# A change to a kernel

A Trainium2 kernel in Tile for eight cores. Each change is traced through the code before it is run; then its result is given, and at the end why.

## The reference

~~~python
import numpy as np
import jax
import jax.numpy as jnp
def _softmax(x, axis=-1):
    return jax.nn.softmax(x, axis=axis)
def _gelu(x):
    return jax.nn.gelu(x, approximate=True)
def _silu(x):
    return jax.nn.silu(x)
def _sigmoid(x):
    return jax.nn.sigmoid(x)
def _layernorm(x, axis=-1, eps=1e-05):
    m = jnp.mean(x, axis=axis, keepdims=True)
    v = jnp.var(x, axis=axis, keepdims=True)
    return (x - m) / jnp.sqrt(v + eps)
def _scatter_add(tgt, idx, src, axis=0):
    return tgt.at[idx].add(src)
def _segment_sum(src, seg, n):
    return jax.ops.segment_sum(src, seg, n)
kernel_name = 'mk_cond_seq_d2_seqx_r4_c5be8f'
def setup_float32(seed: int=0):
    np.random.seed(seed)
    _w = jnp.asarray
    def _rec_inputs():
        import jax
        import jax.numpy as jnp
        _rk = jax.random.key(0)
        x = -0.0003929 + 0.9999 * jax.random.normal(jax.random.fold_in(_rk, 1), (64, 64, 256), jnp.float32)
        _lenS = 64 - jax.random.randint(jax.random.fold_in(_rk, 7), (64,), 0, max(1, 64 // 4) + 1, jnp.int32)
        _lenS2 = 64 - jax.random.randint(jax.random.fold_in(_rk, 8), (64,), 0, max(1, 64 // 4) + 1, jnp.int32)
        cond_256 = -0.0209273 + 1.04763 * jax.random.normal(jax.random.fold_in(_rk, 11), (64, 64), jnp.float32)
        return (x, cond_256)
    x, cond_256 = _rec_inputs()
    def _L0_cond_setup():
        import jax, jax.numpy as jnp
        import numpy as np
        EPS = 1e-06
        def act_quant(x):
            scale = 127.0 / jnp.clip(jnp.max(jnp.abs(x), axis=-1, keepdims=True), 1e-05, None)
            return jnp.clip(jnp.round(x * scale), -128.0, 127.0) / scale
        def weight_quant(w):
            scale = 1.0 / jnp.clip(jnp.mean(jnp.abs(w)), 1e-05, None)
            return jnp.clip(jnp.round(w * scale), -1.0, 1.0) / scale
        key = jax.random.key(0)
        k0, k1, k2, k3, k4 = jax.random.split(key, 5)
        B, S, D, FF, C = (4, 1024, 256, 1024, 64)
        return {'x': jax.random.normal(k0, (B, S, D), jnp.float32), 'cond': jax.random.normal(k1, (B, C), jnp.float32), 'norm_w': jax.random.normal(k2, (D, C), jnp.float32) * 0.02, 'up_w': jax.random.normal(k3, (2 * FF, D), jnp.float32) * 0.02, 'down_w': jax.random.normal(k4, (D, FF), jnp.float32) * 0.02}
    _L0_cond_all = _L0_cond_setup()
    _L0_cond_in = {k: v for k, v in _L0_cond_all.items() if k in ('norm_w', 'up_w', 'down_w')}
    del _L0_cond_all
    def _L1_cond_setup():
        import jax, jax.numpy as jnp
        import numpy as np
        DIM = 256
        BN = 128
        H = 64
        DELTA_SCALE = 0.1
        key = jax.random.key(0)
        ks = jax.random.split(key, 10)
        B, L = (16, 512)
        def init(k, shape, fan_in):
            bound = 1.0 / np.sqrt(fan_in)
            return jax.random.uniform(k, shape, jnp.float32, -bound, bound)
        return {'x': jax.random.normal(ks[0], (B, L, DIM), jnp.float32), 'h_lang': jax.random.normal(ks[1], (B, H), jnp.float32), 'Wd': init(ks[2], (BN, DIM), DIM), 'bd': init(ks[3], (BN,), DIM), 'Wu': init(ks[4], (DIM, BN), BN), 'bu': init(ks[5], (DIM,), BN), 'Wdd': init(ks[6], (BN * DIM, H), H), 'bdd': init(ks[7], (BN * DIM,), H), 'Wdu': init(ks[8], (DIM * BN, H), H), 'bdu': init(ks[9], (DIM * BN,), H)}
    _L1_cond_all = _L1_cond_setup()
    _L1_cond_in = {k: v for k, v in _L1_cond_all.items() if k in ('Wd', 'bd', 'Wu', 'bu', 'Wdd', 'bdd', 'Wdu', 'bdu')}
    del _L1_cond_all
    return {'x': x, 'cond_256': cond_256, 'L0_cond_norm_w': _L0_cond_in['norm_w'], 'L0_cond_up_w': _L0_cond_in['up_w'], 'L0_cond_down_w': _L0_cond_in['down_w'], 'L1_cond_Wd': _L1_cond_in['Wd'], 'L1_cond_bd': _L1_cond_in['bd'], 'L1_cond_Wu': _L1_cond_in['Wu'], 'L1_cond_bu': _L1_cond_in['bu'], 'L1_cond_Wdd': _L1_cond_in['Wdd'], 'L1_cond_bdd': _L1_cond_in['bdd'], 'L1_cond_Wdu': _L1_cond_in['Wdu'], 'L1_cond_bdu': _L1_cond_in['bdu']}
def reference_float32(x, cond_256, L0_cond_norm_w, L0_cond_up_w, L0_cond_down_w, L1_cond_Wd, L1_cond_bd, L1_cond_Wu, L1_cond_bu, L1_cond_Wdd, L1_cond_bdd, L1_cond_Wdu, L1_cond_bdu):
    import jax
    import jax.numpy as jnp
    def _L0_cond_ref(x, cond, norm_w, up_w, down_w):
        import jax, jax.numpy as jnp
        import numpy as np
        EPS = 1e-06
        def act_quant(x):
            scale = 127.0 / jnp.clip(jnp.max(jnp.abs(x), axis=-1, keepdims=True), 1e-05, None)
            return jnp.clip(jnp.round(x * scale), -128.0, 127.0) / scale
        def weight_quant(w):
            scale = 1.0 / jnp.clip(jnp.mean(jnp.abs(w)), 1e-05, None)
            return jnp.clip(jnp.round(w * scale), -1.0, 1.0) / scale
        scale = cond @ norm_w.T + 1.0
        ms = jnp.mean(x * x, axis=-1, keepdims=True)
        h = x * (scale[:, None, :] * jax.lax.rsqrt(ms + EPS))
        u = h @ up_w.T
        val, gate = jnp.split(u, 2, axis=-1)
        h = val * jax.nn.gelu(gate, approximate=False)
        hq = h + jax.lax.stop_gradient(act_quant(h) - h)
        wq = down_w + jax.lax.stop_gradient(weight_quant(down_w) - down_w)
        y = hq @ wq.T
        return y + x
    def _L1_cond_ref(x, h_lang, Wd, bd, Wu, bu, Wdd, bdd, Wdu, bdu):
        import jax, jax.numpy as jnp
        import numpy as np
        DIM = 256
        BN = 128
        H = 64
        DELTA_SCALE = 0.1
        B, L, D = x.shape
        dWd = ((h_lang @ Wdd.T + bdd) * DELTA_SCALE).reshape(B, BN, D)
        dWu = ((h_lang @ Wdu.T + bdu) * DELTA_SCALE).reshape(B, D, BN)
        Wd_b = Wd + dWd
        Wu_b = Wu + dWu
        down = jax.nn.relu(jnp.einsum('bld,bnd->bln', x, Wd_b) + bd)
        up = jnp.einsum('bln,bdn->bld', down, Wu_b) + bu
        return x + up
    x = _L0_cond_ref(x, cond_256, L0_cond_norm_w, L0_cond_up_w, L0_cond_down_w)
    x = _L1_cond_ref(x, cond_256, L1_cond_Wd, L1_cond_bd, L1_cond_Wu, L1_cond_bu, L1_cond_Wdd, L1_cond_bdd, L1_cond_Wdu, L1_cond_bdu)
    return x
_drawn_inputs = setup_float32
def setup_float32(seed=0):
    import zlib
    import numpy as np
    out = dict(_drawn_inputs(seed))
    spreads = {}
    factors = {'L0_cond_norm_w': 8.0, 'L1_cond_bd': 3.165}
    for name, (base, spread) in spreads.items():
        noise = np.random.default_rng([zlib.crc32(name.encode()), seed]).standard_normal(out[name].shape)
        drawn = base * np.exp(spread * noise) if base else spread * noise
        out[name] = jnp.asarray(drawn.astype(out[name].dtype))
    for name, factor in factors.items():
        out[name] = (out[name] * factor).astype(out[name].dtype)
    return out
def setup_inputs():
    return {k: jnp.asarray(v).astype(jnp.bfloat16) for k, v in setup_float32(0).items()}
def reference(**inputs):
    out = reference_float32(**{k: v.astype(jnp.float32) for k, v in inputs.items()})
    return jax.tree.map(lambda v: v.astype(jnp.bfloat16), out)
~~~

## The kernel

This version passes the check below. Lines that stand in the diff are not repeated here, as marked.

~~~python
import concourse.bass as bass
import concourse.tile as tile
from concourse import mybir
from concourse.masks import make_identity
AF = mybir.ActivationFunctionType
ALU = mybir.AluOpType
AX = mybir.AxisListType
BF = mybir.dt.bfloat16
F16 = mybir.dt.float16
F32 = mybir.dt.float32
ALL = ("core_a", "core_b", "hbm")
GROUPS = [list(range(8))]
# ... lines 13 to 18 stand in the diff
        "L1_cond_bdd": (ALL,),
        "L1_cond_Wdu": (ALL, None),
        "L1_cond_bdu": (ALL,),
    }
def kernel(tc: tile.TileContext, ins: dict, outs: list) -> None:
    nc = tc.nc
    x = ins["x"]
    cond = ins["cond_256"]
    norm_w = ins["L0_cond_norm_w"]
    up_w = ins["L0_cond_up_w"]
    down_w = ins["L0_cond_down_w"]
    Wd, bd = ins["L1_cond_Wd"], ins["L1_cond_bd"]
    Wu, bu = ins["L1_cond_Wu"], ins["L1_cond_bu"]
    Wdd, bdd = ins["L1_cond_Wdd"], ins["L1_cond_bdd"]
    Wdu, bdu = ins["L1_cond_Wdu"], ins["L1_cond_bdu"]
    out = outs[0]
    with (
        tc.sbuf_pool(name="const", bufs=1) as cp,
# ... lines 37 to 79 stand in the diff
        nc.vector.tensor_copy(out=idh[:], in_=idb[:])
        BD = cp.tile([128, 2, 64], BF, name="BD")
        nc.vector.memset(BD[:], 0.0)
        BDo = cp.tile([128, 2, 8], BF, name="BDo")
        nc.vector.memset(BDo[:], 0.0)
        ones = cp.tile([128, 128], F32, name="ones")
        nc.vector.memset(ones[:], 1.0)
        mhalf = cp.tile([128, 4], F32, name="mhalf")
        nc.gpsimd.memset(mhalf[:], -0.5)
# ... lines 89 to 285 stand in the diff
~~~

## The check

Each version is built for the chip and then run in the instruction-level simulator with its race detector on. The run must end, and the outputs must be finite and agree with the reference within bounds. A version can fail by a data race, a semaphore race, a deadlock, NaN or inf, wrong values, a read of memory that it has not written, or a refusal by the build. The simulator fills memory that was never written with NaN and refuses most reads of bytes that still belong to an earlier tile. Tile gives a tile its slot at its first write; tiles of one tag take their slots in the order in which the code first writes them, while other ready work may be reordered; a deadlock over slots is found when the kernel is built.

## Change 1, to the kernel above

~~~diff
--- before.py
+++ after.py
@@ -13,6 +13,8 @@
 def input_shard_spec():
     return {
         "x": (ALL, None, None),
+        "L0_cond_up_w": (ALL, None),
+        "L0_cond_down_w": (None, ALL),
         "L1_cond_Wd": (ALL, None),
         "L1_cond_Wu": (ALL, None),
         "L1_cond_Wdd": (ALL, None),
@@ -37,43 +39,48 @@
         tc.sbuf_pool(name="work", bufs=2) as wp,
         tc.psum_pool(name="ps", bufs=2) as pp,
     ):
+        upS = cp.tile([128, 514], BF, name="upS")
+        upT = cp.tile([128, 8, 514], BF, name="upT")
+        dnS = cp.tile([128, 256], BF, name="dnS")
+        wdT = cp.tile([128, 8, 256], BF, name="wdT")
+        gsrc = [cp.tile([128, 8, 256], BF, name=f"gsrc{w}") for w in range(2)]
+        grecv = [cp.tile([128, 8, 256], BF, name=f"grecv{w}") for w in range(2)]
+        fin = [cp.tile([128, 256], BF, name=f"fin{t}") for t in range(4)]
+        every = [cp.tile([128, 8, 256], BF, name=f"every{t}") for t in range(4)]
+        up_sb = cp.tile([128, 2, 256], BF, name="up_sb")
+        nc.sync.dma_start(out=up_sb[:], in_=up_w[:, :].rearrange("(j p) d -> p j d", p=128))
+        dn_sb = cp.tile([128, 2, 128], BF, name="dn_sb")
+        nc.scalar.dma_start(out=dn_sb[:], in_=down_w[:, :].rearrange("(t p) f -> p t f", p=128))
+        cond2 = cp.tile([64, 2, 64], BF, name="cond2")
+        nc.sync.dma_start(out=cond2[:], in_=cond[:, :].rearrange("b (o h) -> b o h", o=1).broadcast_to([64, 2, 64]))
+        wdd = cp.tile([128, 32, 64], BF, name="wdd")
+        nc.sync.dma_start(out=wdd[:], in_=Wdd[:, :].rearrange("(p j) h -> p j h", j=32))
         x_sb = cp.tile([128, 4, 256], BF, name="x_sb")
         nc.sync.dma_start(out=x_sb[:], in_=x[:, :, :].rearrange("b s d -> (b s) d").rearrange("(t p) d -> p t d", p=128))
-        cond2 = cp.tile([64, 2, 64], BF, name="cond2")
-        for j in range(2):
-            nc.scalar.dma_start(out=cond2[:, j, :], in_=cond[:, :])
-        pid = nc.gpsimd.partition_id()
+        nw = cp.tile([128, 2, 64], BF, name="nw")
+        nc.scalar.dma_start(out=nw[:], in_=norm_w[:, :].rearrange("(t p) h -> p t h", p=128))
+        pid = nc.scalar.partition_id()
         cown = cp.tile([8, 2, 64], BF, name="cown")
-        for j in range(2):
-            nc.gpsimd.dma_start(out=cown[:, j, :], in_=cond[bass.ds(pid * 8, 8), :])
-        wdd = cp.tile([128, 16, 2, 64], BF, name="wdd")
-        nc.sync.dma_start(out=wdd[:], in_=Wdd[:, :].rearrange("(n t p) h -> p n t h", n=16, t=2))
+        nc.scalar.dma_start(out=cown[:], in_=cond[bass.ds(pid * 8, 8), :].rearrange("b (o h) -> b o h", o=1).broadcast_to([8, 2, 64]))
         wdu = cp.tile([128, 32, 64], BF, name="wdu")
         nc.sync.dma_start(out=wdu[:], in_=Wdu[:, :].rearrange("(d p) h -> p d h", p=128))
-        nw = cp.tile([128, 2, 64], BF, name="nw")
-        nc.scalar.dma_start(out=nw[:], in_=norm_w[:, :].rearrange("(t p) h -> p t h", p=128))
         wd_n = cp.tile([16, 256], BF, name="wd_n")
-        nc.scalar.dma_start(out=wd_n[:], in_=Wd[:, :])
+        nc.gpsimd.dma_start(out=wd_n[:], in_=Wd[:, :])
         bdd_n = cp.tile([16, 256], BF, name="bdd_n")
-        nc.scalar.dma_start(out=bdd_n[:], in_=bdd[:].rearrange("(n d) -> n d", d=256))
+        nc.gpsimd.dma_start(out=bdd_n[:], in_=bdd[:].rearrange("(n d) -> n d", d=256))
         wu_n = cp.tile([32, 128], BF, name="wu_n")
-        nc.scalar.dma_start(out=wu_n[:], in_=Wu[:, :])
+        nc.gpsimd.dma_start(out=wu_n[:], in_=Wu[:, :])
         bdu_n = cp.tile([32, 128], BF, name="bdu_n")
-        nc.scalar.dma_start(out=bdu_n[:], in_=bdu[:].rearrange("(d n) -> d n", n=128))
-        up_sb = cp.tile([128, 16, 256], BF, name="up_sb")
-        for q in range(4):
-            nc.sync.dma_start(
-                out=up_sb[:, q * 4:(q + 1) * 4, :],
-                in_=up_w[q * 512:(q + 1) * 512, :].rearrange("(j p) d -> p j d", p=128),
-            )
-        dn_sb = cp.tile([128, 2, 1024], BF, name="dn_sb")
-        nc.sync.dma_start(out=dn_sb[:], in_=down_w[:, :].rearrange("(t p) f -> p t f", p=128))
+        nc.gpsimd.dma_start(out=bdu_n[:], in_=bdu[:].rearrange("(d n) -> d n", n=128))
         bd_sb = cp.tile([128, 1], BF, name="bd_sb")
-        nc.scalar.dma_start(out=bd_sb[:], in_=bd[:].rearrange("(p o) -> p o", o=1))
+        nc.gpsimd.dma_start(out=bd_sb[:], in_=bd[:].rearrange("(p o) -> p o", o=1))
         bu_sb = cp.tile([128, 256], BF, name="bu_sb")
-        nc.scalar.dma_start(out=bu_sb[:], in_=bu[:].rearrange("(o d) -> o d", o=1).broadcast_to([128, 256]))
+        nc.gpsimd.dma_start(out=bu_sb[:], in_=bu[:].rearrange("(o d) -> o d", o=1).broadcast_to([128, 256]))
         idb = cp.tile([128, 128], BF, name="idb")
         make_identity(nc, idb[:])
+        warm = cp.tile([128, 8], F32, name="warm")
+        nc.vector.memset(warm[:], 0.0)
+        nc.scalar.activation(out=warm[:], in_=warm[:], func=AF.Gelu)
         idf = cp.tile([128, 128], F32, name="idf")
         nc.vector.tensor_copy(out=idf[:], in_=idb[:])
         idh = cp.tile([128, 128], F16, name="idh")
@@ -89,197 +96,197 @@
         dTp = [cp.tile([128, 2, 128], BF, name=f"dTp{i}") for i in range(2)]
         for i in range(2):
             nc.gpsimd.memset(dTp[i][:], 0.0)
-        ss = cp.tile([128, 4], F32, name="ss")
-        for t in range(4):
-            junk = wp.tile([128, 256], BF, name="junk")
-            nc.scalar.activation(out=junk[:], in_=x_sb[:, t, :], func=AF.Square, accum_out=ss[:, t:t + 1])
-        ms = cp.tile([128, 4], F32, name="ms")
-        nc.vector.tensor_scalar(out=ms[:], in0=ss[:], scalar1=1.0 / 256, scalar2=1e-6, op0=ALU.mult, op1=ALU.add)
-        r = cp.tile([128, 4], F32, name="r")
-        nc.gpsimd.tensor_tensor(out=r[:], in0=ms[:], in1=mhalf[:], op=ALU.pow)
-        ctp = pp.tile([128, 64], BF, name="ctp", tag="tr")
-        nc.tensor.transpose(ctp[:], cond2[:].rearrange("b j h -> b (j h)"), idb[:64, :64])
-        nc.vector.tensor_scalar(out=BD[0:64, 0, :], in0=ctp[0:64, :], scalar1=0.1, scalar2=None, op0=ALU.mult)
-        nc.vector.tensor_scalar(out=BD[64:128, 1, :], in0=ctp[64:128, :], scalar1=0.1, scalar2=None, op0=ALU.mult)
-        base_n = cp.tile([16, 256], F32, name="base_n")
-        nc.vector.scalar_tensor_tensor(out=base_n[:], in0=bdd_n[:], scalar=0.1, in1=wd_n[:], op0=ALU.mult, op1=ALU.add)
-        bpd = pp.tile([128, 2, 16], F32, name="bpd", tag="mm")
-        for dt in range(2):
-            nc.tensor.transpose(bpd[:, dt, :], base_n[:, dt * 128:(dt + 1) * 128], idf[:16, :16])
-        base_d = cp.tile([128, 16, 2], F32, name="base_d")
-        nc.vector.tensor_copy(out=base_d[:], in_=bpd[:].rearrange("p t n -> p n t"))
-        base_un = cp.tile([32, 128], F32, name="base_un")
-        nc.vector.scalar_tensor_tensor(out=base_un[:], in0=bdu_n[:], scalar=0.1, in1=wu_n[:], op0=ALU.mult, op1=ALU.add)
-        bpu = pp.tile([128, 32], F32, name="bpu", tag="mm")
-        nc.tensor.transpose(bpu[:], base_un[:], idf[:32, :32])
-        base_u = cp.tile([128, 32], F32, name="base_u")
-        nc.vector.tensor_copy(out=base_u[:], in_=bpu[:])
-        gsrc = [cp.tile([128, 8, 32 * 8], BF, name=f"gsrc{w}") for w in range(2)]
-        grecv = [cp.tile([128, 8, 32 * 8], BF, name=f"grecv{w}") for w in range(2)]
-        for w in range(2):
-            src = wdd[:].rearrange("p n t h -> p n (t h)") if w == 0 else wdu[:].rearrange("p (e s) h -> p e (s h)", s=2)
-            base = base_d[:].rearrange("p n t -> p (n t)") if w == 0 else base_u[:]
-            for g in range(2):
-                tp = pp.tile([128, 8, 128], BF, name="tp", tag="tr")
-                for i in range(8):
-                    nc.tensor.transpose(tp[:, i, :], src[:, g * 8 + i, :], idb[:])
-                wT = wp.tile([128, 8, 128], BF, name="wT")
-                if g == 0:
-                    nc.vector.tensor_copy(out=wT[:], in_=tp[:])
-                else:
-                    nc.scalar.copy(out=wT[:], in_=tp[:])
-                for m in range(2):
+        with tc.collective(
+            replica_groups=GROUPS, sems=8,
+            shared_outs=[upT[:], wdT[:], grecv[0][:], grecv[1][:]] + [e[:] for e in every],
+        ) as cc:
+            asum = cp.tile([128, 1], F32, name="asum")
+            junk2 = cp.tile([128, 256], BF, name="junk2")
+            nc.scalar.activation(out=junk2[:], in_=dn_sb[:].rearrange("p t f -> p (t f)"), func=AF.Abs, accum_out=asum[:])
+            nc.scalar.copy(out=upS[:, 512:514].bitcast(F32), in_=asum[:])
+            tpu = pp.tile([128, 2, 256], BF, name="tpu", tag="tr")
+            for dt in range(2):
+                for j in range(2):
+                    nc.tensor.transpose(tpu[:, dt, j * 128:(j + 1) * 128], up_sb[:, j, dt * 128:(dt + 1) * 128], idb[:])
+            nc.vector.tensor_copy(out=upS[:, 0:512], in_=tpu[:].rearrange("p t f -> p (t f)"))
+            cc.remote_dma_broadcast_einops(upT[:], upS[:], remote_sem=cc.sems[0], repeat="R p f -> S p R f")
+            cc.wait_inc(cc.sems[0], 16, acquire=[upT[:]])
+            tpd = pp.tile([128, 256], BF, name="tpd", tag="tr")
+            for dt in range(2):
+                nc.tensor.transpose(tpd[:, dt * 128:(dt + 1) * 128], dn_sb[:, dt, :], idb[:])
+            dnT = cp.tile([128, 256], BF, name="dnT")
+            nc.vector.tensor_copy(out=dnT[:], in_=tpd[:])
+            ctp = pp.tile([128, 64], BF, name="ctp", tag="tr")
+            nc.tensor.transpose(ctp[:], cond2[:].rearrange("b j h -> b (j h)"), idb[:64, :64])
+            nc.vector.tensor_scalar(out=BD[0:64, 0, :], in0=ctp[0:64, :], scalar1=0.1, scalar2=None, op0=ALU.mult)
+            nc.vector.tensor_scalar(out=BD[64:128, 1, :], in0=ctp[64:128, :], scalar1=0.1, scalar2=None, op0=ALU.mult)
+            base_n = cp.tile([16, 256], F32, name="base_n")
+            nc.vector.scalar_tensor_tensor(out=base_n[:], in0=bdd_n[:], scalar=0.1, in1=wd_n[:], op0=ALU.mult, op1=ALU.add)
+            base_nv = base_n[:].rearrange("n (p t) -> n t p", t=2)
+            bpd = pp.tile([128, 2, 16], F32, name="bpd", tag="mm")
+            for t in range(2):
+                nc.tensor.transpose(bpd[:, t, :], base_nv[:, t, :], idf[:16, :16])
+            base_d = cp.tile([128, 16, 2], F32, name="base_d")
+            nc.vector.tensor_copy(out=base_d[:], in_=bpd[:].rearrange("p t n -> p n t"))
+            base_un = cp.tile([32, 128], F32, name="base_un")
+            nc.vector.scalar_tensor_tensor(out=base_un[:], in0=bdu_n[:], scalar=0.1, in1=wu_n[:], op0=ALU.mult, op1=ALU.add)
+            bpu = pp.tile([128, 32], F32, name="bpu", tag="mm")
+            nc.tensor.transpose(bpu[:], base_un[:], idf[:32, :32])
+            base_u = cp.tile([128, 32], F32, name="base_u")
+            nc.vector.tensor_copy(out=base_u[:], in_=bpu[:])
+            bases = [base_d[:].rearrange("p n t -> p (n t)"), base_u[:]]
+            def gen(w):
+                wT = cp.tile([128, 2048], BF, name=f"wT{w}")
+                src = wdd if w == 0 else wdu
+                for g in range(2):
+                    tp = pp.tile([128, 8, 128], BF, name="tp", tag="tr")
+                    for i in range(8):
+                        e = g * 8 + i
+                        nc.tensor.transpose(tp[:, i, :], src[:, 2 * e:2 * e + 2, :].rearrange("p s h -> p (s h)"), idb[:])
+                    if w == 0:
+                        nc.scalar.copy(out=wT[:].rearrange("q (p j) -> q j p", j=16)[:, g * 8:(g + 1) * 8, :], in_=tp[:])
+                    else:
+                        nc.scalar.copy(out=wT[:, g * 1024:(g + 1) * 1024], in_=tp[:].rearrange("q i p -> q (i p)"))
+                for m in range(4):
                     mp = pp.tile([128, 4, 2, 64], F32, name="mp", tag="mm")
                     for i in range(4):
-                        nc.tensor.matmul(mp[:, i, :, :].rearrange("p s b -> p (s b)"), lhsT=wT[:, m * 4 + i, :], rhs=BD[:].rearrange("p s b -> p (s b)"), start=True, stop=True)
-                    k0 = g * 16 + m * 8
+                        e = m * 4 + i
+                        nc.tensor.matmul(mp[:, i, :, :].rearrange("p s b -> p (s b)"), lhsT=wT[:, e * 128:(e + 1) * 128], rhs=BD[:].rearrange("p s b -> p (s b)"), start=True, stop=True)
+                    k0 = m * 8
                     if w == 0:
-                        o4 = gsrc[0][:].rearrange("p s (n b t) -> p n t s b", b=8, t=2)
-                        for i in range(4):
-                            n = g * 8 + m * 4 + i
-                            nc.vector.tensor_tensor(
-                                out=o4[:, n], in0=mp[:, i, :, :].rearrange("p t (s b) -> p t s b", b=8),
-                                in1=base[:, 2 * n:2 * n + 2].rearrange("p (t s b) -> p t s b", s=1, b=1).broadcast_to([128, 2, 8, 8]),
-                                op=ALU.add)
+                        o4 = gsrc[0][:].rearrange("p s (k b) -> p k s b", b=8)[:, k0:k0 + 8]
                     else:
-                        nc.vector.tensor_tensor(
-                            out=gsrc[1][:].rearrange("p s (b k) -> p k s b", k=32)[:, k0:k0 + 8],
-                            in0=mp[:].rearrange("p i t (s b) -> p (i t) s b", b=8),
-                            in1=base[:, k0:k0 + 8].rearrange("p (k s b) -> p k s b", s=1, b=1).broadcast_to([128, 8, 8, 8]),
-                            op=ALU.add)
-        with tc.collective(replica_groups=GROUPS, shared_outs=[g_[:] for g_ in grecv], sems=2) as cc:
-            for w in range(2):
-                cc.remote_dma_broadcast_einops(grecv[w][:], gsrc[w][:], remote_sem=cc.sems[w], rearrange="R p S f -> S p R f")
-            for w in range(2):
-                cc.wait_inc(cc.sems[w], 16, acquire=[grecv[w][:]])
-        cop = pp.tile([128, 8], BF, name="cop", tag="tr")
-        nc.tensor.transpose(cop[:], cown[:].rearrange("b j h -> b (j h)"), idb[:8, :8])
-        nc.vector.tensor_copy(out=BDo[0:64, 0, :], in_=cop[0:64, :])
-        nc.vector.tensor_copy(out=BDo[64:128, 1, :], in_=cop[64:128, :])
-        nwp = pp.tile([128, 128], BF, name="nwp", tag="tr")
-        nc.tensor.transpose(nwp[:], nw[:].rearrange("p t h -> p (t h)"), idb[:])
-        nwT = cp.tile([128, 128], BF, name="nwT")
-        nc.vector.tensor_copy(out=nwT[:], in_=nwp[:])
-        scp = pp.tile([128, 2, 8], F32, name="scp", tag="mm")
-        nc.tensor.matmul(scp[:].rearrange("p t b -> p (t b)"), lhsT=nwT[:], rhs=BDo[:].rearrange("p t b -> p (t b)"), start=True, stop=True)
-        sc = cp.tile([128, 2, 8], F32, name="sc")
-        nc.vector.tensor_scalar(out=sc[:], in0=scp[:], scalar1=1.0, scalar2=None, op0=ALU.add)
-        hT = cp.tile([128, 2, 512], BF, name="hT")
-        for tt in range(2):
-            xp = pp.tile([128, 2, 4, 64], BF, name="xp", tag="tr")
-            for dt in range(2):
-                for u in range(2):
-                    nc.tensor.transpose(xp[:, dt, 2 * u:2 * u + 2, :].rearrange("p b s -> p (b s)"), x_sb[:, tt * 2 + u, dt * 128:(dt + 1) * 128], idb[:])
-            for dt in range(2):
-                nc.vector.tensor_tensor(
-                    out=hT[:, dt, tt * 256:(tt + 1) * 256].rearrange("p (b s) -> p b s", b=4),
-                    in0=xp[:, dt, :, :],
-                    in1=sc[:, dt, tt * 4:(tt + 1) * 4].rearrange("p (b o) -> p b o", o=1).broadcast_to([128, 4, 64]),
-                    op=ALU.mult)
-        upT = cp.tile([128, 2, 2048], BF, name="upT")
-        for q in (2, 0, 3, 1):
-            tp = pp.tile([128, 2, 512], BF, name="tpu", tag="tr")
-            for dt in range(2):
-                for j in range(4):
-                    nc.tensor.transpose(tp[:, dt, j * 128:(j + 1) * 128], up_sb[:, q * 4 + j, dt * 128:(dt + 1) * 128], idb[:])
-            nc.vector.tensor_copy(out=upT[:, :, q * 512:(q + 1) * 512], in_=tp[:])
-        asum = cp.tile([128, 1], F32, name="asum")
-        junk2 = cp.tile([128, 2048], BF, name="junk2")
-        dnf = dn_sb[:].rearrange("p t f -> p (t f)")
-        nc.scalar.activation(out=junk2[:], in_=dnf, func=AF.Abs, accum_out=asum[:])
-        smp = pp.tile([128, 1], F32, name="smp", tag="mm")
-        nc.tensor.matmul(smp[:], lhsT=ones[:], rhs=asum[:], start=True, stop=True)
-        mw = cp.tile([128, 1], F32, name="mw")
-        nc.vector.tensor_scalar(out=mw[:], in0=smp[:], scalar1=1.0 / (256 * 1024), scalar2=1e-5, op0=ALU.mult, op1=ALU.max)
-        sw = cp.tile([128, 1], F32, name="sw")
-        nc.vector.reciprocal(out=sw[:], in_=mw[:])
-        tq = cp.tile([128, 2048], BF, name="tq")
-        nc.vector.tensor_scalar(out=tq[:], in0=dnf, scalar1=sw[:], scalar2=192.0, op0=ALU.mult, op1=ALU.add)
-        tq2 = cp.tile([128, 2, 1024], BF, name="tq2")
-        nc.vector.tensor_scalar(out=tq2[:].rearrange("p t f -> p (t f)"), in0=tq[:], scalar1=193.0, scalar2=191.0, op0=ALU.min, op1=ALU.max)
-        wdT = cp.tile([128, 8, 256], BF, name="wdT")
-        for g in range(2):
-            tp = pp.tile([128, 4, 256], BF, name="tpd", tag="tr")
-            for j in range(4):
+                        o4 = gsrc[1][:].rearrange("p s (b k) -> p k s b", k=32)[:, k0:k0 + 8]
+                    nc.vector.tensor_tensor(
+                        out=o4, in0=mp[:].rearrange("p i t (s b) -> p (i t) s b", b=8),
+                        in1=bases[w][:, k0:k0 + 8].rearrange("p (k s b) -> p k s b", s=1, b=1).broadcast_to([128, 8, 8, 8]),
+                        op=ALU.add)
+                cc.remote_dma_broadcast_einops(grecv[w][:], gsrc[w][:], remote_sem=cc.sems[2 + w], rearrange="R p S f -> S p R f")
+                cc.wait_inc(cc.sems[2 + w], 16, acquire=[grecv[w][:]])
+            gen(0)
+            ss = cp.tile([128, 4], F32, name="ss")
+            for t in range(4):
+                junk = wp.tile([128, 256], BF, name="junk")
+                nc.scalar.activation(out=junk[:], in_=x_sb[:, t, :], func=AF.Square, accum_out=ss[:, t:t + 1])
+            ms = cp.tile([128, 4], F32, name="ms")
+            nc.vector.tensor_scalar(out=ms[:], in0=ss[:], scalar1=1.0 / 256, scalar2=1e-6, op0=ALU.mult, op1=ALU.add)
+            r = cp.tile([128, 4], F32, name="r")
+            nc.gpsimd.tensor_tensor(out=r[:], in0=ms[:], in1=mhalf[:], op=ALU.pow)
+            nwp = pp.tile([128, 128], BF, name="nwp", tag="tr")
+            nc.tensor.transpose(nwp[:], nw[:].rearrange("p t h -> p (t h)"), idb[:])
+            nwT = cp.tile([128, 128], BF, name="nwT")
+            nc.vector.tensor_copy(out=nwT[:], in_=nwp[:])
+            cop = pp.tile([128, 8], BF, name="cop", tag="tr")
+            nc.tensor.transpose(cop[:], cown[:].rearrange("b j h -> b (j h)"), idb[:8, :8])
+            nc.vector.tensor_copy(out=BDo[0:64, 0, :], in_=cop[0:64, :])
+            nc.vector.tensor_copy(out=BDo[64:128, 1, :], in_=cop[64:128, :])
+            scp = pp.tile([128, 2, 8], F32, name="scp", tag="mm")
+            nc.tensor.matmul(scp[:].rearrange("p t b -> p (t b)"), lhsT=nwT[:], rhs=BDo[:].rearrange("p t b -> p (t b)"), start=True, stop=True)
+            sc = cp.tile([128, 2, 8], F32, name="sc")
+            nc.vector.tensor_scalar(out=sc[:], in0=scp[:], scalar1=1.0, scalar2=None, op0=ALU.add)
+            hT = cp.tile([128, 2, 512], BF, name="hT")
+            for tt in range(2):
+                xp = pp.tile([128, 2, 4, 64], BF, name="xp", tag="tr")
                 for dt in range(2):
-                    nc.tensor.transpose(tp[:, j, dt * 128:(dt + 1) * 128], tq2[:, dt, (g * 4 + j) * 128:(g * 4 + j + 1) * 128], idb[:])
-            nc.vector.tensor_scalar(out=wdT[:, g * 4:(g + 1) * 4, :], in0=tp[:], scalar1=-192.0, scalar2=None, op0=ALU.add)
-        qd = {}
-        def stage_up(t):
-            h = wp.tile([128, 1024], BF, name="h", tag="h")
-            am = wp.tile([128, 2], F32, name="am", tag="am")
-            for hf in range(2):
-                gp = pp.tile([128, 512], F32, name="gp", tag="gp")
-                vp = pp.tile([128, 512], F32, name="vp", tag="vp")
-                for k in range(2):
-                    nc.tensor.matmul(gp[:], lhsT=hT[:, k, t * 128:(t + 1) * 128], rhs=upT[:, k, 1024 + hf * 512:1024 + (hf + 1) * 512], start=(k == 0), stop=(k == 1))
-                for k in range(2):
-                    nc.tensor.matmul(vp[:], lhsT=hT[:, k, t * 128:(t + 1) * 128], rhs=upT[:, k, hf * 512:(hf + 1) * 512], start=(k == 0), stop=(k == 1))
-                gl = wp.tile([128, 512], BF, name="gl", tag="gl")
-                nc.scalar.activation(out=gl[:], in_=gp[:], func=AF.Gelu, scale=r[:, t:t + 1])
-                nc.vector.scalar_tensor_tensor(out=h[:, hf * 512:(hf + 1) * 512], in0=vp[:], scalar=r[:, t:t + 1], in1=gl[:], op0=ALU.mult, op1=ALU.mult)
-                nc.vector.tensor_reduce(out=am[:, hf:hf + 1], in_=h[:, hf * 512:(hf + 1) * 512], axis=AX.X, op=ALU.max, apply_absolute_value=True)
-            t1 = wp.tile([128, 1], F32, name="t1", tag="t1")
-            nc.vector.tensor_scalar(out=t1[:], in0=am[:, 0:1], scalar1=am[:, 1:2], scalar2=1e-5, op0=ALU.max, op1=ALU.max)
-            inv = wp.tile([128, 1], F32, name="inv", tag="inv")
-            nc.vector.reciprocal(out=inv[:], in_=t1[:])
-            s = wp.tile([128, 1], F32, name="s", tag="s")
-            nc.vector.tensor_scalar(out=s[:], in0=inv[:], scalar1=127.0, scalar2=None, op0=ALU.mult)
-            dq = wp.tile([128, 1], F32, name="dq", tag="dq")
-            nc.vector.tensor_scalar(out=dq[:], in0=t1[:], scalar1=mw[:], scalar2=1.0 / 127.0, op0=ALU.mult, op1=ALU.mult)
-            qq = wp.tile([128, 1024], F16, name="qq", tag="qq")
-            nc.vector.tensor_scalar(out=qq[:], in0=h[:], scalar1=s[:], scalar2=1536.0, op0=ALU.mult, op1=ALU.add)
-            qd[t] = (qq, dq)
-        fin = [cp.tile([128, 256], BF, name=f"fin{t}") for t in range(4)]
-        every = [cp.tile([128, 8, 256], BF, name=f"every{t}") for t in range(4)]
-        def stage_down(t):
-            qq, dq = qd[t]
-            tp = pp.tile([128, 8, 128], F16, name="tpq", tag="tr")
-            for j in range(8):
-                nc.tensor.transpose(tp[:, j, :], qq[:, j * 128:(j + 1) * 128], idh[:])
-            qT = wp.tile([128, 8, 128], BF, name="qT", tag="qT")
-            nc.scalar.activation(out=qT[:], in_=tp[:], func=AF.Copy, bias=-1536.0)
-            dp = pp.tile([128, 256], F32, name="dp", tag="mm")
-            for j in range(8):
-                nc.tensor.matmul(dp[:], lhsT=qT[:, j, :], rhs=wdT[:, j, :], start=(j == 0), stop=(j == 7))
-            x1 = wp.tile([128, 256], BF, name="x1", tag="x1")
-            nc.vector.scalar_tensor_tensor(out=x1[:], in0=dp[:], scalar=dq[:], in1=x_sb[:, t, :], op0=ALU.mult, op1=ALU.add)
-            x1b = wp.tile([128, 256], F32, name="x1b", tag="x1b")
-            nc.gpsimd.tensor_tensor(out=x1b[:], in0=x1[:], in1=bu_sb[:], op=ALU.add)
-            xtp = pp.tile([128, 2, 128], BF, name="xtp", tag="tr")
-            for dt in range(2):
-                nc.tensor.transpose(xtp[:, dt, :], x1[:, dt * 128:(dt + 1) * 128], idb[:])
-            x1T = wp.tile([128, 2, 128], BF, name="x1T", tag="x1T")
-            nc.vector.tensor_copy(out=x1T[:], in_=xtp[:])
-            np_ = pp.tile([128, 128], F32, name="np_", tag="mm")
-            for b in range(2):
-                bb = t * 2 + b
+                    for u in range(2):
+                        nc.tensor.transpose(xp[:, dt, 2 * u:2 * u + 2, :].rearrange("p b s -> p (b s)"), x_sb[:, tt * 2 + u, dt * 128:(dt + 1) * 128], idb[:])
                 for dt in range(2):
-                    nc.tensor.matmul(
-                        np_[:, b * 64:(b + 1) * 64],
-                        lhsT=grecv[0][:].rearrange("p r (n b t) -> p (r n) b t", b=8, t=2)[:, :, bb, dt],
-                        rhs=x1T[:, dt, b * 64:(b + 1) * 64], start=(dt == 0), stop=(dt == 1))
-            dT = dTp[t % 2]
-            for b in range(2):
-                nc.scalar.activation(out=dT[:, b, b * 64:(b + 1) * 64], in_=np_[:, b * 64:(b + 1) * 64], func=AF.Relu, bias=bd_sb[:])
-            upp = pp.tile([128, 256], F32, name="upp", tag="mm")
-            for b in range(2):
-                bb = t * 2 + b
-                nc.tensor.matmul(upp[:].rearrange("p (r k) -> p r k", r=8), lhsT=dT[:, b, :], rhs=grecv[1][:].rearrange("p r (b k) -> p r b k", b=8)[:, :, bb, :], start=(b == 0), stop=(b == 1))
-            nc.vector.tensor_tensor(out=fin[t][:], in0=upp[:], in1=x1b[:], op=ALU.add)
-        stage_up(0)
-        stage_up(1)
-        stage_down(0)
-        stage_up(2)
-        stage_down(1)
-        stage_up(3)
-        stage_down(2)
-        stage_down(3)
-        ofl = out[:, :, :].rearrange("b s d -> (b s) d").rearrange("(r t p) d -> t p r d", r=8, t=4)
-        with tc.collective(replica_groups=GROUPS, shared_outs=[e[:] for e in every], sems=4) as cc:
-            for t in range(4):
-                cc.remote_dma_broadcast_einops(every[t][:], fin[t][:], remote_sem=cc.sems[t], repeat="R p f -> S p R f")
-            for t in range(4):
-                cc.wait_inc(cc.sems[t], 16, acquire=[every[t][:]])
-        for t in range(4):
-            nc.sync.dma_start(out=ofl[t], in_=every[t][:])
+                    nc.vector.tensor_tensor(
+                        out=hT[:, dt, tt * 256:(tt + 1) * 256].rearrange("p (b s) -> p b s", b=4),
+                        in0=xp[:, dt, :, :],
+                        in1=sc[:, dt, tt * 4:(tt + 1) * 4].rearrange("p (b o) -> p b o", o=1).broadcast_to([128, 4, 64]),
+                        op=ALU.mult)
+            smp = pp.tile([128, 8], F32, name="smp", tag="mm")
+            nc.tensor.matmul(smp[:], lhsT=ones[:], rhs=upT[:, :, 512:514].bitcast(F32).rearrange("p r o -> p (r o)"), start=True, stop=True)
+            sms = cp.tile([128, 1], F32, name="sms")
+            nc.vector.tensor_reduce(out=sms[:], in_=smp[:], axis=AX.X, op=ALU.add)
+            mw = cp.tile([128, 1], F32, name="mw")
+            nc.vector.tensor_scalar(out=mw[:], in0=sms[:], scalar1=1.0 / (256 * 1024), scalar2=1e-5, op0=ALU.mult, op1=ALU.max)
+            sw = cp.tile([128, 1], F32, name="sw")
+            nc.vector.reciprocal(out=sw[:], in_=mw[:])
+            tq = cp.tile([128, 256], BF, name="tq")
+            nc.vector.tensor_scalar(out=tq[:], in0=dnT[:], scalar1=sw[:], scalar2=192.0, op0=ALU.mult, op1=ALU.add)
+            tq2 = cp.tile([128, 256], BF, name="tq2")
+            nc.vector.tensor_scalar(out=tq2[:], in0=tq[:], scalar1=193.0, scalar2=191.0, op0=ALU.min, op1=ALU.max)
+            nc.vector.tensor_scalar(out=dnS[:], in0=tq2[:], scalar1=-192.0, scalar2=None, op0=ALU.add)
+            cc.remote_dma_broadcast_einops(wdT[:], dnS[:], remote_sem=cc.sems[1], repeat="R p f -> S p R f")
+            cc.wait_inc(cc.sems[1], 16, acquire=[wdT[:]])
+            qd = {}
+            upv = upT[:, :, 0:512].rearrange("p r (t f) -> p r t f", t=2)
+            def stage_up(t):
+                h = wp.tile([128, 1024], BF, name="h", tag="h")
+                for hf in range(2):
+                    gp = pp.tile([128, 512], F32, name="gp", tag="gp")
+                    vp = pp.tile([128, 512], F32, name="vp", tag="vp")
+                    for k in range(2):
+                        nc.tensor.matmul(gp[:].rearrange("p (r f) -> p r f", r=2), lhsT=hT[:, k, t * 128:(t + 1) * 128], rhs=upv[:, 4 + 2 * hf:6 + 2 * hf, k, :], start=(k == 0), stop=(k == 1))
+                    for k in range(2):
+                        nc.tensor.matmul(vp[:].rearrange("p (r f) -> p r f", r=2), lhsT=hT[:, k, t * 128:(t + 1) * 128], rhs=upv[:, 2 * hf:2 + 2 * hf, k, :], start=(k == 0), stop=(k == 1))
+                    gl = wp.tile([128, 512], BF, name="gl", tag="gl")
+                    nc.scalar.activation(out=gl[:], in_=gp[:], func=AF.Gelu, scale=r[:, t:t + 1])
+                    nc.vector.tensor_tensor(out=h[:, hf * 512:(hf + 1) * 512], in0=vp[:], in1=gl[:], op=ALU.mult)
+                hm = wp.tile([128, 512], BF, name="hm", tag="hm")
+                nc.vector.tensor_tensor(out=hm[:], in0=h[:, 0:512], in1=h[:, 512:1024], op=ALU.abs_max)
+                am = wp.tile([128, 1], F32, name="am", tag="am")
+                nc.vector.tensor_reduce(out=am[:], in_=hm[:], axis=AX.X, op=ALU.max, apply_absolute_value=True)
+                t1 = wp.tile([128, 1], F32, name="t1", tag="t1")
+                nc.vector.tensor_scalar(out=t1[:], in0=am[:], scalar1=r[:, t:t + 1], scalar2=1e-5, op0=ALU.mult, op1=ALU.max)
+                inv = wp.tile([128, 1], F32, name="inv", tag="inv")
+                nc.vector.reciprocal(out=inv[:], in_=t1[:])
+                s = wp.tile([128, 1], F32, name="s", tag="s")
+                nc.vector.tensor_scalar(out=s[:], in0=inv[:], scalar1=r[:, t:t + 1], scalar2=127.0, op0=ALU.mult, op1=ALU.mult)
+                dq = wp.tile([128, 1], F32, name="dq", tag="dq")
+                nc.vector.tensor_scalar(out=dq[:], in0=t1[:], scalar1=mw[:], scalar2=1.0 / 127.0, op0=ALU.mult, op1=ALU.mult)
+                qq = wp.tile([128, 1024], F16, name="qq", tag="qq")
+                nc.vector.tensor_scalar(out=qq[:], in0=h[:], scalar1=s[:], scalar2=1536.0, op0=ALU.mult, op1=ALU.add)
+                qd[t] = (qq, dq)
+            def stage_down(t):
+                qq, dq = qd[t]
+                tp = pp.tile([128, 8, 128], F16, name="tpq", tag="tr")
+                for j in range(8):
+                    nc.tensor.transpose(tp[:, j, :], qq[:, j * 128:(j + 1) * 128], idh[:])
+                qT = wp.tile([128, 8, 128], BF, name="qT", tag="qT")
+                nc.scalar.activation(out=qT[:], in_=tp[:], func=AF.Copy, bias=-1536.0)
+                dp = pp.tile([128, 256], F32, name="dp", tag="mm")
+                for j in range(8):
+                    nc.tensor.matmul(dp[:], lhsT=qT[:, j, :], rhs=wdT[:, j, :], start=(j == 0), stop=(j == 7))
+                x1 = wp.tile([128, 256], BF, name="x1", tag="x1")
+                nc.vector.scalar_tensor_tensor(out=x1[:], in0=dp[:], scalar=dq[:], in1=x_sb[:, t, :], op0=ALU.mult, op1=ALU.add)
+                x1b = wp.tile([128, 256], F32, name="x1b", tag="x1b")
+                nc.gpsimd.tensor_tensor(out=x1b[:], in0=x1[:], in1=bu_sb[:], op=ALU.add)
+                xtp = pp.tile([128, 2, 128], BF, name="xtp", tag="tr")
+                x1v = x1[:].rearrange("q (p t) -> q t p", t=2)
+                for dt in range(2):
+                    nc.tensor.transpose(xtp[:, dt, :], x1v[:, dt, :], idb[:])
+                x1T = wp.tile([128, 2, 128], BF, name="x1T", tag="x1T")
+                nc.scalar.copy(out=x1T[:], in_=xtp[:])
+                np_ = pp.tile([128, 128], F32, name="np_", tag="mm")
+                for b in range(2):
+                    bb = t * 2 + b
+                    for dt in range(2):
+                        nc.tensor.matmul(
+                            np_[:, b * 64:(b + 1) * 64],
+                            lhsT=grecv[0][:].rearrange("p r (n t b) -> p (r n) t b", b=8, t=2)[:, :, dt, bb],
+                            rhs=x1T[:, dt, b * 64:(b + 1) * 64], start=(dt == 0), stop=(dt == 1))
+                dT = dTp[t % 2]
+                nc.scalar.activation(
+                    out=dT[:].rearrange("p b s -> p (b s)").rearrange("p (k s) -> p k s", s=64)[:, 0:4:3, :],
+                    in_=np_[:].rearrange("p (b s) -> p b s", b=2), func=AF.Relu, bias=bd_sb[:])
+                upp = pp.tile([128, 256], F32, name="upp", tag="mm")
+                for b in range(2):
+                    bb = t * 2 + b
+                    nc.tensor.matmul(upp[:].rearrange("p (r k) -> p r k", r=8), lhsT=dT[:, b, :], rhs=grecv[1][:].rearrange("p r (b k) -> p r b k", b=8)[:, :, bb, :], start=(b == 0), stop=(b == 1))
+                nc.vector.tensor_tensor(out=fin[t][:], in0=upp[:], in1=x1b[:], op=ALU.add)
+                cc.remote_dma_broadcast_einops(every[t][:], fin[t][:], remote_sem=cc.sems[4 + t], repeat="R p f -> S p R f")
+                cc.wait_inc(cc.sems[4 + t], 16, acquire=[every[t][:]])
+                ofl = out[:, :, :].rearrange("b s d -> (b s) d").rearrange("(r t p) d -> t p r d", r=8, t=4)
+                nc.sync.dma_start(out=ofl[t], in_=every[t][:])
+            stage_up(0)
+            gen(1)
+            stage_up(1)
+            stage_down(0)
+            stage_up(2)
+            stage_down(1)
+            stage_up(3)
+            stage_down(2)
+            stage_down(3)
~~~

### Trace

1. The hunks, in order.
   - The shard spec splits `up_w` by rows ([256,256] per core) and `down_w` by columns ([256,128]).
   - The loads move between queues. `wdd` becomes [128,32,64], `cond2`/`cown` use one broadcast DMA each, and `pid` moves to `nc.scalar`. `warm` is new, and shared buffers are declared first.
   - One `tc.collective` with `sems=8` now spans all the compute after the setup of constants. It has new broadcasts of `upS` and `dnS`, a `gen(w)` function, `r` folded into `s`, an even/odd split of d, one Relu per tile, and the output DMAs inside.

2. Does the Wdd permutation agree with its readers?
   - The shard has 4096 rows, row = n*256+d. With `"(p j) h -> p j h", j=32`, the row is 32p+j.
   - The transpose of `src[:, 2*e:2*e+2, :]` puts (s h) on partitions and p on columns, for row 32p+2e+s. The scalar copy places it at column c = 16p+e, so row = 2c+s.
   - Chunk n = c//128 has d = 2*(c%128)+s. First column: c=0, rows 0 and 1. Middle: p=8, e=0 gives c=128, row 256, which is n=1, d=0. Last: c=2047, rows 4094 and 4095, n=15, d=254 and 255.
   - The product's k = 2n+t. `base_nv` takes `"n (p t) -> n t p"`, so `base_d[p,n,t]` is base[n,2p+t], the same d.
   - `gsrc[0]` stores (k b) = (n t b), and the reader uses `"p r (n t b) -> p (r n) t b"`. The n step is 16 elements, and 16*16 = 256 is the r step, so (r n) merges to 128 columns.
   - `x1v[:, dt, :]` is x1[2p+dt]. The contraction order agrees on both sides.

3. Wdu: row = d*128+p. `src[:, 2e:2e+2]` gives d = 2e+s, the copy leaves chunk e at e*128, and k = 2e+s = d. `base_u` is [n, d], and `gsrc[1]` (b k) is read by `"p r (b k) -> p r b k"`. For m=0, k0=0; for m=3, k0=24, ending at 32. Consistent.

4. up_w: `tpu[:, dt, j*128...]` holds row j*128+f of the shard, at d = dt*128+partition. `upv[:, r, t, f]` is therefore row r*256+f.
   - Gate with hf=0 uses r 4:6, rows 1024..1535; hf=1 uses 6:8. Value uses 0:2 and 2:4.
   - The operand is [128,2,256], and the output view of `gp` has the same shape: 512 fp32, one bank.

5. Are the tail columns of `upS` sound? `asum` is written through `accum_out`, then copied as one fp32 at byte 1024. The vector copy writes bytes 0..1023, so the two writes are disjoint, and the broadcast reads all 1028 bytes after both.
   - At the receiver, the row step is 514 bf16 = 257 fp32, so `bitcast(F32)` keeps 4-byte alignment. The SBUF page of the Trainium skill asks only for element alignment.
   - The matmul with `ones` gives [128,8]; the reduce gives the total over 256*1024 weights, matching the divisor.

6. Down weights: `dnT[f,d]` is scaled, offset by 192 so bf16 rounds to integers, and clipped to 191..193. Subtracting 192 gives -1, 0 or 1, exact in bf16. `wdT[:, r, :]` is f = r*128+p, the chunk that `qT[:, j, :]` contracts.

7. Does moving `r` change the quantisation? Now h = v*gl without r, t1 = max(am*r, 1e-5), s = r*127/t1, and dq = t1*mw/127. r is positive, being a power of a mean square, so max|r*h| = r*max|h|. `abs_max` of the two halves followed by an absolute max reduction covers all 1024 columns. The result is equal up to bf16 rounding.

8. The Relu: 256 columns split into four of 64; `0:4:3` selects 0 and 3, which are b=0 s 0..63 and b=1 s 64..127. The old code wrote exactly those. The other two blocks remain zero from the memset. `np_` holds two groups in one bank, but they run one after another, so a start clearing bits does not hit an open group.

9. PSUM: tags `tr`, `mm`, `gp` and `vp`, two slots each, each tile at most 2 KiB (`tp`: 8*128*2 = 2048). That makes 8 banks.
   - `tr` trips in code order run tpu, tpd, ctp, two for gen(0), nwp, and so on. Each is evacuated before its tag needs its third slot, and no evacuation waits for a later tile of that tag.
   - `gen(1)` holds `mp` only until the addition into `gsrc[1]`.
   - In the work pool, `qq` 0 and 1 are live, `stage_down(0)` releases 0, then `stage_up(2)` takes it. The same alternation holds through tile 3.

10. Can the waits lock the eight cores? Semaphores used: 0 upT, 2 grecv[0], 1 wdT, 3 grecv[1], 4..7 every. That is eight, and each is used once.
    - Every wait is for 16 and follows its own broadcast; both touch the same destination, which ties them in order.
    - `dnS` depends on wait 0 through `upT`; `fin` depends on waits 1, 2 and 3. No broadcast needs a later wait, and every core traces the same order. Even if one in-order queue carries all broadcasts and waits, the first unfinished broadcast can always proceed. `pow` behind wait 2 needs only `x_sb` and `mhalf`. No cycle found.

11. Could a peer write into a buffer still owned by something else? `upT`, `wdT`, `grecv` and `every` are separate names in the bufs=1 pool, listed in `shared_outs`, each received once. Readers come after `acquire`. `upS`, `dnS`, `gsrc` and `fin` are never rewritten after their broadcast. The output DMA reads `every[t]` after its acquire.

12. Remaining operands. `cown` uses a scalar-engine register on a scalar DMA, so the register and queue agree. A repeated DMA source is permitted by the skill's DMA page. GpSimd touches only SBUF. Each `tensor_tensor` has at most one PSUM input (`vp` with `gl`, `mp` with a base, `xp` with `sc`, `upp` with `x1b`). `warm` is set to zero before its Gelu. SBUF use shrinks: `wT0` and `wT1` take 8 KiB, but the full weights shrink by more.

13. The indices and values close by hand. The riskiest new access is the remote write into `upT` and its fp32 tail, closed by `cc.wait_inc(cc.sems[0], 16, acquire=[upT[:]])` before `smp` and `stage_up`. What remains open is how the builder handles compute inside one long collective, which no printed line shows to fail. The forecast is a pass.

Verdict before the run: it passes the check (chance of passing: 77 in 100).

### Result

The version produced NaN or inf.

~~~text
concourse.bass_interp.WorkerFailure: Worker process crashed during simulation: 1 (exit code 1)
Worker 1 raised bass_rust.NonfiniteError: upS_103 has 1 nan elements, 0.0015199416342412452%
~~~

## Trying a fix

The message reports one NaN in `upS` on worker 1. The tile has 128 * 514 = 65792 bf16 elements, and 1/65792 is 0.00152%. An unwritten column would hold 128 NaNs, not one. The line that sets it off is `nc.scalar.copy(out=upS[:, 512:514].bitcast(F32), in_=asum[:])`: it stores an fp32 sum across two bf16 elements. Element 512 then holds the low 16 mantissa bits, which are arbitrary. Patterns 0x7F81 to 0x7FFF and 0xFF81 to 0xFFFF, 254 of 65536, read as bf16 NaN; over 128 sums on eight cores about four are expected. Step 5 checked bytes and alignment, not how the two halves read as bf16. A repair can ship real bf16 numbers without losing much of the sum's accuracy: a rounded part and its remainder, added in fp32 after receipt. No other bitcast is printed.

~~~diff
--- before.py
+++ after.py
@@ -104,5 +104,6 @@
             junk2 = cp.tile([128, 256], BF, name="junk2")
             nc.scalar.activation(out=junk2[:], in_=dn_sb[:].rearrange("p t f -> p (t f)"), func=AF.Abs, accum_out=asum[:])
-            nc.scalar.copy(out=upS[:, 512:514].bitcast(F32), in_=asum[:])
+            nc.scalar.copy(out=upS[:, 512:513], in_=asum[:])
+            nc.vector.scalar_tensor_tensor(out=upS[:, 513:514], in0=upS[:, 512:513], scalar=-1.0, in1=asum[:], op0=ALU.mult, op1=ALU.add)
             tpu = pp.tile([128, 2, 256], BF, name="tpu", tag="tr")
             for dt in range(2):
@@ -198,5 +199,7 @@
                         op=ALU.mult)
             smp = pp.tile([128, 8], F32, name="smp", tag="mm")
-            nc.tensor.matmul(smp[:], lhsT=ones[:], rhs=upT[:, :, 512:514].bitcast(F32).rearrange("p r o -> p (r o)"), start=True, stop=True)
+            asr = cp.tile([128, 8, 1], F32, name="asr")
+            nc.vector.tensor_tensor(out=asr[:], in0=upT[:, :, 512:513], in1=upT[:, :, 513:514], op=ALU.add)
+            nc.tensor.matmul(smp[:], lhsT=ones[:], rhs=asr[:].rearrange("p r o -> p (r o)"), start=True, stop=True)
             sms = cp.tile([128, 1], F32, name="sms")
             nc.vector.tensor_reduce(out=sms[:], in_=smp[:], axis=AX.X, op=ALU.add)
~~~

Both tail elements become finite bf16 numbers, and their fp32 sum keeps the total to about 2^-17 relative, so few ternary thresholds can move. The payload stays 514 elements, and `asr` adds only 32 bytes of data per partition. The new read of `upT` still follows `acquire`. The remaining risk is a second fault that the early stop hid: later broadcasts, slot order or output values were never reached. That weighs more than the new arithmetic. Chance of passing: 80 in 100.

The patched version stopped with an error in the simulator.

~~~text
concourse.bass_interp.WorkerFailure: Worker process crashed during simulation: 1 (exit code 1), 2 (exit code 1), 3 (exit code 1), 4 (exit code 1), 5 (exit code 1), 6 (exit code 1), 7 (exit code 1), 8 (exit code 1)
Worker 1 raised NotImplementedError: DVE TensorTensor wait:S[DVE_88]>=37 out=[dt.bfloat16@hm_334_set:[[512, 128], [1, 512]]] in=[dt.bfloat16@h_315_set:[[1024, 128], [1, 512]], dt.bfloat16@h_315_set+512:[[1024, 128], [1, 512]]] op=AluOpType.abs_max  update:S[DVE_88]++1 layer=timed_kernel: abs_max has no VectorE implementation on trn2 (neuron-cc rejects it); use GpSimd
(The other workers' errors are in this exception's `raised`, and on stderr.)
~~~

### A second try, on top of the first

The first fault is gone: no NaN is reported, worker 1 ran past the `upS` broadcast, and another fault it hid now shows. The message names a VectorE TensorTensor with output `hm`, inputs `h` at offsets 0 and 512, and `op=AluOpType.abs_max`, which has no VectorE implementation on trn2. The line is `nc.vector.tensor_tensor(out=hm[:], ... op=ALU.abs_max)`, which the change added; step 7 checked its arithmetic only. All eight workers crashed; only worker 1's error is printed. A repair must give `am` the largest absolute value of all 1024 columns through an operation that VectorE has. The following `tensor_reduce` with `apply_absolute_value=True` does this alone on `h`, as the earlier version did by halves. The message names GpSimd, but going there would add an engine crossing. No other `abs_max` is printed.

~~~diff
--- before.py
+++ after.py
@@ -229,8 +229,6 @@
                     nc.scalar.activation(out=gl[:], in_=gp[:], func=AF.Gelu, scale=r[:, t:t + 1])
                     nc.vector.tensor_tensor(out=h[:, hf * 512:(hf + 1) * 512], in0=vp[:], in1=gl[:], op=ALU.mult)
-                hm = wp.tile([128, 512], BF, name="hm", tag="hm")
-                nc.vector.tensor_tensor(out=hm[:], in0=h[:, 0:512], in1=h[:, 512:1024], op=ALU.abs_max)
                 am = wp.tile([128, 1], F32, name="am", tag="am")
-                nc.vector.tensor_reduce(out=am[:], in_=hm[:], axis=AX.X, op=ALU.max, apply_absolute_value=True)
+                nc.vector.tensor_reduce(out=am[:], in_=h[:], axis=AX.X, op=ALU.max, apply_absolute_value=True)
                 t1 = wp.tile([128, 1], F32, name="t1", tag="t1")
                 nc.vector.tensor_scalar(out=t1[:], in0=am[:], scalar1=r[:, t:t + 1], scalar2=1e-5, op0=ALU.mult, op1=ALU.max)
~~~

The reduction reads both halves of `h` after their writes and yields the same maximum exactly, using an operation form that the passing version already ran at 512 columns. Dropping `hm` frees work-pool space and adds no slot wait. `stage_down`, the strided Relu, the final broadcasts and the output values have not been shown to complete, so a third hidden fault is the main risk. The traced layouts and semaphore counts make it the smaller chance. Chance of passing: 86 in 100.

The patched version passed the check.

The pass confirms that both faults are gone: the tail is shipped as two true bf16 numbers, and VectorE no longer gets the refused operation (the patched version was not run on a chip). It cures both, giving up the exact fp32 sum and the `hm` fold. "No other bitcast is printed": `smp` read `upT` through one, also replaced. "slot order" was not unreached; the build checks slot deadlocks.

## Why change 1 failed

The message counts NaN over `upS` as bf16, the dtype in which the tile is declared and in which the broadcast reads `upS[:]`, and a finite fp32 can leave a low half that is no finite bf16. Before the change `asum` stayed in its own F32 tile and was read there.

The second rule is that an ALU operation must exist on the engine that runs it. `abs_max` has no VectorE form on trn2. The earlier code took absolute maxima by `tensor_reduce` alone.

On a chip only the checker objects to the fp32 tail: `smp` reads the tail as fp32 and `upv` reads only columns 0 to 511 (not run).

The trace in hindsight. Step 5 visited the very line and went wrong. It asked "Are the tail columns of `upS` sound?" and tested that the writes are disjoint, that the step is "257 fp32" and that 4-byte alignment holds. Those numbers are right, but it assumed that fp32 bytes may be read through a bf16 view, as the broadcast reads `upS[:]`. The declaration `upS = cp.tile([128, 514], BF, name="upS")`, beside `.bitcast(F32)` on two of its columns, raised the next question: what do those bits read as in bf16?

Step 7 proved the value of `abs_max` and did not ask whether `nc.vector` has it. The change introduced that operation, so no passing version had vouched for it.

Step 10 reasons as if waits might occupy a queue ("`pow` behind wait 2"). `cc.wait_inc` executes nothing here; it makes later accesses of the `acquire` buffer wait for the count. Its finding of no cycle agrees with the patched version, which ran to the end. Step 13 named the fp32 tail as part of the riskiest access, yet closed it by ordering alone, which says nothing about how the bytes are scanned.

To carry over. When a change packs fp32 values into a bf16 tile through a bitcast, check how each half reads in the dtype of every view through which it is read, since the simulator tests for NaN in that dtype. Sending a rounded part and its remainder as two bf16 numbers avoids the NaN. When a change brings in a new operation, check that its engine has it as well as that its arithmetic is right.
